# A change to a kernel

A Trainium2 kernel in Tile. Each change is traced through the code before it is run; then its result is given, and at the end why.

## The inputs

The reference program's inputs, by name, type and shape:

~~~text
L0_attn_a_x: float32 [16, 256, 128]
L0_attn_a_w_in: float32 [384, 128]
L0_attn_a_b_in: float32 [384]
L0_attn_a_w_out: float32 [128, 128]
L0_attn_a_b_out: float32 [128]
L0_attn_b_W_x: float32 [128, 96]
L0_attn_b_W_dt: float32 [64, 128]
L0_attn_b_b_dt: float32 [128]
L0_attn_b_A_log: float32 [128, 16]
L0_attn_b_D: float32 [128]
L0_attn_b_W_out: float32 [128, 128]
L0_attn_b_b_out: float32 [128]
L0_ffn_gate_w: float32 [128, 8]
L0_ffn_w1: float32 [8, 128, 512]
L0_ffn_w2: float32 [8, 512, 128]
~~~

## The kernel

This version passes the check below. Lines that stand in the diff are not repeated here, as marked.

~~~python
from contextlib import ExitStack
import concourse.bass as bass
import concourse.tile as tile
from concourse import mybir
from concourse.bass import ts
from concourse.masks import make_identity
from concourse._compat import with_exitstack
F32 = mybir.dt.float32
BF16 = mybir.dt.bfloat16
I32 = mybir.dt.int32
U32 = mybir.dt.uint32
AF = mybir.ActivationFunctionType
ALU = mybir.AluOpType
AX = mybir.AxisListType
PSUM = bass.MemoryType.PSUM
P = 128
L = 256
TB = 512
NSEQ = TB // L
NTT = TB // P
NGR = 2
SL = 256
BIG = 3.0e38
RSQRT = float(0x5F3759DF)
@with_exitstack
def tile_layers(
    ctx: ExitStack,
    tc: tile.TileContext,
    xT: bass.AP,
    wvT: bass.AP,
    bv: bass.AP,
    woT: bass.AP,
    bo: bass.AP,
    w_x: bass.AP,
    w_dt: bass.AP,
    b_dt: bass.AP,
    a_log: bass.AP,
    d_skip: bass.AP,
    w_so: bass.AP,
    b_so: bass.AP,
    gate_w: bass.AP,
    w1: bass.AP,
    w2: bass.AP,
    outT: bass.AP,
):
    nc = tc.nc
    NTOK = xT.shape[1]
    NE, _, FF = w1.shape
    NFC = FF // P
    R = w_dt.shape[0]
    NS = a_log.shape[1]
    GT = NTOK // NGR
    GB = GT // TB
# ... lines 54 to 87 stand in the diff
    bdt_s = load("bdt_s", [P, 1], b_dt, nc.scalar)
    na_s = load("na_s", [P, NS], a_log, nc.scalar)
    dsk_s = load("dsk_s", [P, 1], d_skip, nc.scalar)
    wso_s = load("wso_s", [P, P], w_so, nc.scalar)
# ... lines 92 to 106 stand in the diff
        channel_multiplier=-1,
    )
    rank = const.tile([P, GN, NE], F32, tag="rank", name="rank")
    for e in range(NE):
        nc.gpsimd.memset(rank[:, :, e : e + 1], float(NE - e))
    tcarry = filled("tcarry", [P, NE, GN], 1.0)
    nc.gpsimd.memset(tcarry[:, :, 0:1], 0.0)
    tileno = const.tile([1, NJ, NE], F32, tag="tileno", name="tileno")
    nc.gpsimd.iota(
# ... lines 116 to 153 stand in the diff
    nc.vector.tensor_copy(bow, bo_s.to_broadcast([P, P]))
    matmul(pb[:, 0:P], bvw, wo_s, True, False)
    matmul(pb[:, 0:P], bow, ident, False, True)
# ... lines 157 to 175 stand in the diff
        )
        for _ in range(3):
# ... lines 178 to 241 stand in the diff
        ohs, tops = [], []
        for i in range(2):
            top, at, oh = small(f"top{i}", 1), small(f"at{i}", 1), small(f"oh{i}")
            nc.vector.tensor_reduce(top, lg, AX.X, ALU.max)
            nc.vector.tensor_tensor(oh, lg, wide(top), ALU.is_equal)
            nc.vector.tensor_tensor(oh, oh, rank, ALU.mult)
            nc.vector.tensor_reduce(at, oh, AX.X, ALU.max)
            nc.vector.tensor_tensor(oh, rank, wide(at), ALU.is_equal)
            if i == 0:
                rest = small("rest")
                nc.vector.scalar_tensor_tensor(rest, oh, -BIG, lg, ALU.mult, ALU.add)
                lg = rest
            ohs.append(oh)
# ... lines 255 to 265 stand in the diff
            cum.rearrange("p e t -> p (e t)"), tcarry.rearrange("p e t -> p (e t)"),
            tot.rearrange("p e t -> p (e t)"), 0.0, ALU.mult, ALU.add,
        )
        ni = by_expert("ni", 1, I32)
        nc.vector.tensor_scalar(ni, cum[:, :, GN - 1 : GN], float(SL - 1), None, ALU.add)
        nc.vector.tensor_scalar(ni, ni, 8, None, ALU.arith_shift_right)
        nt, ends = by_expert("nt", 1), by_expert("ends", 1)
        nc.vector.tensor_copy(nt, ni)
        nc.vector.tensor_tensor_scan(
# ... lines 275 to 329 stand in the diff
            e = nc.sync.value_load(s["eji"][0:1, j : j + 1], min_val=0, max_val=NE - 1)
            w1t = fp.tile([P, FF], F32, tag="w1t", name=f"w1t{n}")
            nc.sync.dma_start(out=w1t, in_=w1[bass.ds(e, 1)].rearrange("o d f -> d (o f)"))
            w2t = fp.tile([P, NFC, P], F32, tag="w2t", name=f"w2t{n}")
# ... lines 334 to 542 stand in the diff
    from concourse.bass_utils import run_bass_kernel_spmd
    a = {k.removeprefix("L0_"): np.asarray(v) for k, v in inputs.items()}
    x = a["attn_a_x"]
    b, l, d = x.shape
    heads = 16
    wv = a["attn_a_w_in"].reshape(heads, 3, d // heads, d)[:, 2].reshape(d, d)
    bv = a["attn_a_b_in"].reshape(heads, 3, d // heads)[:, 2].reshape(d, 1)
    laid = {
        "xT": x.reshape(b * l, d).T,
        "wvT": wv.T,
        "bv": bv,
        "woT": a["attn_a_w_out"].T,
        "bo": a["attn_a_b_out"].reshape(d, 1),
        "w_x": a["attn_b_W_x"],
        "w_dt": a["attn_b_W_dt"],
        "b_dt": a["attn_b_b_dt"].reshape(d, 1),
        "a_log": a["attn_b_A_log"],
        "d_skip": a["attn_b_D"].reshape(d, 1),
        "w_so": a["attn_b_W_out"],
        "b_so": a["attn_b_b_out"].reshape(d, 1),
        "gate_w": a["ffn_gate_w"],
        "w1": a["ffn_w1"],
        "w2": a["ffn_w2"],
    }
    nc = bacc.Bacc("TRN2", target_bir_lowering=False, num_devices=1)
    arrays, args = {}, []
    for name, v in laid.items():
        v = np.ascontiguousarray(v)
        arrays[f"in_{name}"] = v
        args.append(
            nc.dram_tensor(f"in_{name}", v.shape, mybir.dt.from_np(v.dtype), kind="ExternalInput").ap()
        )
    args.append(nc.dram_tensor("out_T", (d, b * l), F32, kind="ExternalOutput").ap())
    with tile.TileContext(nc) as tc:
        tile_layers(tc, *args)
    r = run_bass_kernel_spmd(nc, [arrays], core_ids=[0])
    return np.ascontiguousarray(r.results[0]["out_T"].T).reshape(b, l, d)
~~~

## The check

Each version is built for the chip and then run in the instruction-level simulator with its race detector on. The run must end, and the outputs must be finite and agree with the reference within bounds. A version can fail by a data race, a semaphore race, a deadlock, NaN or inf, wrong values, a read of memory that it has not written, or a refusal by the build. The simulator fills memory that was never written with NaN and refuses most reads of bytes that still belong to an earlier tile. Tile gives a tile its slot at its first write; tiles of one tag take their slots in the order in which the code first writes them, while other ready work may be reordered; a deadlock over slots is found when the kernel is built. The race detector takes semaphore waits and drains, with what follows from them, as order. Queue order serves between TensorE's matmuls and transposes, except in the row-tile case below; on another engine it does not order a compute instruction's write after an earlier compute instruction's read, whatever the distance. It also counts as data races, when nothing orders them, two engines on one PSUM bank and 32-partition quadrant, reads included; two matmuls from different row tiles of one tiling mode into one bank and quadrant; and two Pool instructions in which different Q7 cores both read or both write the same 16 partitions, the cores being counted from each operand's start partition. A wait on an engine's compute instruction covers its earlier compute instructions. Most reads of SBUF or PSUM bytes last written under another tensor's name are refused, padding included.

## Change 1, to the kernel above

~~~diff
--- before.py
+++ after.py
@@ -54,34 +54,32 @@
     GN = GT // P
     NJ = (2 * GT + NE * (SL - 1)) // SL
     SC = SL // P
+    W = P + 1
+    NSL = NJ * SL
     const = ctx.enter_context(tc.tile_pool(name="const", bufs=1))
     res = ctx.enter_context(tc.tile_pool(name="res", bufs=2))
     wk = ctx.enter_context(tc.tile_pool(name="wk", bufs=2))
-    sm = ctx.enter_context(tc.tile_pool(name="sm", bufs=1))
+    sm = ctx.enter_context(tc.tile_pool(name="sm", bufs=2))
     fp = ctx.enter_context(tc.tile_pool(name="fp", bufs=3))
     sp = ctx.enter_context(tc.tile_pool(name="sp", bufs=2))
-    ps_h = ctx.enter_context(tc.tile_pool(name="ps_h", bufs=2, space=PSUM))
-    ps_y = ctx.enter_context(tc.tile_pool(name="ps_y", bufs=1, space=PSUM))
-    ps_t = ctx.enter_context(tc.tile_pool(name="ps_t", bufs=2, space=PSUM))
-    ps_b = ctx.enter_context(tc.tile_pool(name="ps_b", bufs=2, space=PSUM))
-    ps_s = ctx.enter_context(tc.tile_pool(name="ps_s", bufs=1, space=PSUM))
+    ps = ctx.enter_context(tc.tile_pool(name="ps", bufs=1, space=PSUM))
     def matmul(out, lhsT, rhs, start=True, stop=True):
         nc.tensor.matmul(out=out, lhsT=lhsT, rhs=rhs, start=start, stop=stop)
-    def bank(pool, tag, name, shape=(P, TB)):
-        return pool.tile(list(shape), F32, tag=tag, name=name)
+    def bank(tag, name, shape=(P, TB)):
+        return ps.tile(list(shape), F32, tag=tag, name=name)
     def load(name, shape, src, engine):
         t = const.tile(shape, F32, tag=name, name=name)
         engine.dma_start(out=t, in_=src)
         return t
+    def load_x(b):
+        t = wk.tile([P, TB], F32, tag="xT", name=f"xT_{b}", bufs=4)
+        nc.sync.dma_start(out=t, in_=xT[:, ts(b, TB)])
+        return t
     wv_s = load("wv_s", [P, P], wvT, nc.scalar)
     wo_s = load("wo_s", [P, P], woT, nc.scalar)
+    xT_s = {b: load_x(b) for b in range(4)}
     bv_s = load("bv_s", [P, 1], bv, nc.scalar)
     bo_s = load("bo_s", [P, 1], bo, nc.scalar)
-    xT_s = []
-    for b in range(NTOK // TB):
-        t = wk.tile([P, TB], F32, tag="xT", name=f"xT_{b}", bufs=3)
-        nc.sync.dma_start(out=t, in_=xT[:, ts(b, TB)])
-        xT_s.append(t)
     gw_s = load("gw_s", [P, NE], gate_w, nc.scalar)
     wx_s = load("wx_s", [P, R + 2 * NS], w_x, nc.scalar)
     wdt_s = load("wdt_s", [R, P], w_dt, nc.scalar)
@@ -92,15 +90,17 @@
     bso_s = load("bso_s", [P, 1], b_so, nc.scalar)
     ident = const.tile([P, P], F32, tag="ident", name="ident")
     make_identity(nc, ident)
-    def filled(name, shape, value, dtype=F32, engine=None):
+    def filled(name, shape, value, dtype=F32):
         t = const.tile(shape, dtype, tag=name, name=name)
-        (engine or nc.gpsimd).memset(t, value)
+        nc.gpsimd.memset(t, value)
         return t
-    one_c = filled("one_c", [P, 1], 1.0)
-    lneps = filled("lneps", [P, 1], 13.815510557964274)
-    ones_l = filled("ones_l", [P, L], 1.0)
+    ones_d = filled("ones_d", [P, P], 1.0 / P)
+    blank = filled("blank", [P, SC, W], 0.0)
+    nc.gpsimd.iota(
+        blank[:, :, P : P + 1].bitcast(U32), pattern=[[1, SC], [0, 1]], base=2 * GT,
+        channel_multiplier=SC,
+    )
     onesb = filled("onesb", [P, P], 1.0, BF16)
-    ones_d = filled("ones_d", [P, P], 1.0 / P)
     before = const.tile([P, P], BF16, tag="before", name="before")
     nc.gpsimd.affine_select(
         out=before, in_=onesb, pattern=[[1, P]], compare_op=ALU.is_gt, fill=0.0, base=0,
@@ -116,38 +116,42 @@
         tileno, pattern=[[1, NJ], [0, NE]], base=0, channel_multiplier=0,
         allow_small_or_imprecise_dtypes=True,
     )
-    sel = const.tile([96, 2 * NS, P], BF16, tag="sel", name="sel")
-    for q in range(3):
-        nc.vector.tensor_copy(
-            sel[32 * q : 32 * q + 32],
-            ident[:32, :32].unsqueeze(2).to_broadcast([32, 2 * NS, P]),
+    goal = const.tile([P, 2, GN], U32, tag="goal", name="goal")
+    nc.gpsimd.iota(goal, pattern=[[1, 2], [2 * P, GN]], base=0, channel_multiplier=2)
+    one_c = filled("one_c", [P, 1], 1.0)
+    lneps = filled("lneps", [P, 1], 13.815510557964274)
+    ones_l = filled("ones_l", [P, L], 1.0)
+    decay = []
+    for i in range(2):
+        t = const.tile([P, 2, NSEQ, L], F32, tag=f"decay{i}", name=f"decay{i}")
+        nc.gpsimd.memset(t[:, :, :, 0:1], 0.0)
+        decay.append(t)
+    slots = [
+        [tc.dram_tile([NSL, W], F32, name=f"slots{k}_{g}") for k in range(2)] for g in range(NGR)
+    ]
+    ys = [tc.dram_tile([2 * GT + SL, P], F32, name=f"ys_{g}") for g in range(NGR)]
+    def clear(g, k):
+        nc.sync.dma_start(
+            out=slots[g][k - 1].rearrange("(j p c) w -> p j (c w)", p=P, c=SC),
+            in_=blank.rearrange("p c w -> p (c w)").unsqueeze(1).to_broadcast([P, NJ, SC * W]),
         )
-    ZW = NJ * SC * P // 16
-    zero = filled("zero", [P, ZW], 0.0)
-    slots, yslots = [], []
-    for g in range(NGR):
-        s = tc.dram_tile([NJ * SL, P], F32, name=f"slots_{g}")
-        view = s.rearrange("(p r) d -> p (r d)", p=P)
-        for k in range(16):
-            nc.gpsimd.dma_start(out=view[:, ts(k, ZW)], in_=zero)
-        slots.append(s)
-        yslots.append(tc.dram_tile([NJ * SL, P], F32, name=f"yslots_{g}"))
-    pt = bank(ps_t, "t", "wvt_p")
+    clear(0, 1)
+    pt = bank("t", "wvt_p")
     nc.tensor.transpose(pt[:, 0:P], wv_s, ident)
     wv_t = wk.tile([P, P], F32, tag="wtmp", name="wv_t")
     nc.vector.tensor_copy(wv_t, pt[:, 0:P])
-    pw = bank(ps_t, "t", "watt_p")
+    pw = bank("h", "watt_p")
     matmul(pw[:, 0:P], wv_t, wo_s)
     wvo = wk.tile([P, P], F32, tag="wtmp", name="wvo")
     nc.vector.tensor_copy(wvo, pw[:, 0:P])
     centre = wk.tile([P, P], F32, tag="wtmp", name="centre")
-    nc.vector.tensor_tensor(centre, ident, ones_d, ALU.subtract)
-    pw = bank(ps_t, "t", "wcen_p")
+    nc.gpsimd.tensor_tensor(centre, ident, ones_d, ALU.subtract)
+    pw = bank("t", "wcen_p")
     matmul(pw[:, 0:P], centre, wvo)
     iw = const.tile([P, 2, P], F32, tag="iw", name="iw")
-    nc.vector.tensor_copy(iw[:, 0, :], ident)
+    nc.gpsimd.tensor_copy(iw[:, 0, :], ident)
     nc.vector.tensor_copy(iw[:, 1, :], pw[:, 0:P])
-    pb = bank(ps_t, "t", "batt_p")
+    pb = bank("h", "batt_p")
     bvw = wk.tile([P, P], F32, tag="wtmp", name="bvw")
     nc.vector.tensor_copy(bvw, bv_s.to_broadcast([P, P]))
     bow = wk.tile([P, P], F32, tag="wtmp", name="bow")
@@ -157,19 +161,20 @@
     batt = const.tile([P, P], F32, tag="batt", name="batt")
     nc.vector.tensor_copy(batt, pb[:, 0:P])
     st = [dict() for _ in range(NGR)]
-    def rows(g, tag, bufs=None):
-        return res.tile([P, GN, P], F32, tag=tag, name=f"{tag}_{g}", bufs=bufs)
+    for g in range(NGR):
+        st[g]["x"] = res.tile([P, GN, P], F32, tag="x", name=f"x_{g}")
+        st[g]["stats"] = res.tile([P, GN, 6], F32, tag="stats", name=f"stats_{g}")
+    def rows(tag, name):
+        return res.tile([P, GN, P], F32, tag=tag, name=name, bufs=3)
     def rstd_of(stats, n, name):
-        def small(tag, dtype=F32):
-            return sm.tile([P, n], dtype, tag=f"{tag}{n}", name=f"{tag}_{name}", bufs=2)
-        mean, d, m2, v = small("mean"), small("dif"), small("m2"), small("var")
-        nc.vector.tensor_tensor(mean, stats[:, :, 1], stats[:, :, 4], ALU.add)
-        nc.vector.tensor_scalar(mean, mean, 0.5, None, ALU.mult)
+        def small(tag):
+            return sm.tile([P, n], F32, tag=f"{tag}{n}", name=f"{tag}_{name}")
+        mean, d, v = small("mean"), small("dif"), small("var")
         nc.vector.tensor_tensor(d, stats[:, :, 1], stats[:, :, 4], ALU.subtract)
-        nc.vector.tensor_tensor(m2, stats[:, :, 2], stats[:, :, 5], ALU.add)
+        nc.vector.tensor_tensor(v, stats[:, :, 2], stats[:, :, 5], ALU.add)
         nc.vector.scalar_tensor_tensor(d, d, 0.25, d, ALU.mult, ALU.mult)
-        nc.vector.tensor_scalar(m2, m2, 1.0 / P, 1e-5, ALU.mult, ALU.add)
-        nc.vector.tensor_tensor(v, m2, d, ALU.add)
+        nc.vector.tensor_scalar(v, v, 1.0 / P, 1e-5, ALU.mult, ALU.add)
+        nc.vector.tensor_tensor(v, v, d, ALU.add)
         r, t = small("rstd"), small("rt")
         nc.vector.tensor_scalar(
             r.bitcast(I32), v.bitcast(I32), -0.5, RSQRT, ALU.mult, ALU.add
@@ -178,64 +183,80 @@
             nc.vector.tensor_tensor(t, r, r, ALU.mult)
             nc.vector.scalar_tensor_tensor(t, t, -0.5, v, ALU.mult, ALU.mult)
             nc.vector.scalar_tensor_tensor(r, t, 1.5, r, ALU.add, ALU.mult)
-        return mean, r
-    def normalize(out, x, stats, lo, n, name):
+        nc.vector.tensor_tensor(mean, stats[:, :, 1], stats[:, :, 4], ALU.add)
+        nc.vector.scalar_tensor_tensor(mean, mean, -0.5, r, ALU.mult, ALU.mult)
+        return r, mean
+    def statistics(g, lo, n):
         for t in range(lo, lo + n):
-            nc.vector.bn_stats(out=stats[:, t, :], in_=x[:, t, :])
-        mean, r = rstd_of(stats[:, lo : lo + n, :], n, name)
+            nc.vector.bn_stats(out=st[g]["stats"][:, t, :], in_=st[g]["x"][:, t, :])
+    def normalize(out, g, lo, n, r, m):
         for t in range(n):
-            nc.vector.tensor_scalar(
-                out[:, lo + t, :], x[:, lo + t, :], mean[:, t : t + 1], r[:, t : t + 1],
-                ALU.subtract, ALU.mult,
+            nc.scalar.activation(
+                out[:, t, :], st[g]["x"][:, lo + t, :], AF.Identity,
+                bias=m[:, t : t + 1], scale=r[:, t : t + 1],
             )
-    def transposed(x, lo, name):
-        pt = bank(ps_t, "t", name)
+    def transposed(x, lo, tag, name):
+        pt = bank(tag, name)
         for t in range(NTT):
             nc.tensor.transpose(pt[:, ts(t, P)], x[:, lo + t, :], ident)
         return pt
-    def attention(g, b):
+    def attention(g, half):
         s = st[g]
-        if b == 0:
-            s["x"], s["xn"] = rows(g, "x"), rows(g, "xn")
-            s["stats"] = res.tile([P, GN, 6], F32, tag="stats", name=f"stats_{g}")
-        xt = xT_s[g * GB + b]
+        n = 2 * NTT
+        lo = half * n
         pas = []
-        for k in range(NTT // 2):
-            pa = bank(ps_h, "h", f"pa_{g}_{b}_{k}", [P, 2, 2, P])
-            for i in range(2):
-                matmul(pa[:, i], xt[:, ts(2 * k + i, P)], iw)
+        for i in range(2):
+            b = g * GB + 2 * half + i
+            if b + 4 < NTOK // TB and b not in xT_s:
+                xT_s[b] = load_x(b)
+            xt = xT_s.pop(b)
+            pa = bank("BC"[i], f"pa_{b}", [P, NTT, 2, P])
+            for t in range(NTT):
+                matmul(pa[:, t], xt[:, ts(t, P)], iw)
             pas.append(pa)
-        sts = sm.tile([P, NTT, 6], F32, tag="sts", name=f"sts_{g}_{b}", bufs=2)
-        for t in range(NTT):
-            nc.vector.bn_stats(out=sts[:, t, :], in_=pas[t // 2][:, t % 2, 0, :])
-        _, r = rstd_of(sts, NTT, f"a{g}_{b}")
-        lo = b * NTT
-        for t in range(NTT):
-            x = s["x"][:, lo + t, :]
+            if b + 4 < NTOK // TB:
+                xT_s[b + 4] = load_x(b + 4)
+        yield
+        sts = sm.tile([P, n, 6], F32, tag="sts", name=f"sts_{g}_{half}")
+        for t in range(n):
+            nc.vector.bn_stats(out=sts[:, t, :], in_=pas[t // NTT][:, t % NTT, 0, :])
+        r, _ = rstd_of(sts, n, f"a{g}_{half}")
+        for t in range(n):
             nc.vector.scalar_tensor_tensor(
-                x, pas[t // 2][:, t % 2, 1, :], r[:, t : t + 1], batt, ALU.mult, ALU.add
+                s["x"][:, lo + t, :], pas[t // NTT][:, t % NTT, 1, :], r[:, t : t + 1], batt,
+                ALU.mult, ALU.add,
             )
-        for k in range(NTT // 2):
-            x = s["x"][:, lo + 2 * k : lo + 2 * k + 2, :]
-            nc.vector.tensor_tensor(x, x, pas[k][:, :, 0, :], ALU.add)
-        gate(g, b, 1)
-    def gate(g, b, k):
+        for i in range(2):
+            x = s["x"][:, lo + i * NTT : lo + (i + 1) * NTT, :]
+            nc.vector.tensor_tensor(x, x, pas[i][:, :, 0, :], ALU.add)
+        yield
+        yield from gate(g, half, 1)
+    def gate(g, half, k):
         s = st[g]
-        if b == 0:
+        n = 2 * NTT
+        lo = half * n
+        if half == 0:
             s["lg"] = res.tile([P, GN, NE], F32, tag="lg", name=f"lg{k}_{g}")
-        lo = b * NTT
-        normalize(s["xn"], s["x"], s["stats"], lo, NTT, f"f{k}_{g}_{b}")
-        pt = transposed(s["xn"], lo, f"xnT{k}_{g}_{b}")
-        xnT = wk.tile([P, TB], F32, tag="xnT", name=f"xnTs{k}_{g}_{b}")
-        nc.scalar.copy(xnT, pt)
-        lp = bank(ps_b, "bc", f"lp{k}_{g}_{b}", [P, NTT, NE])
-        for t in range(NTT):
-            matmul(lp[:, t, :], xnT[:, ts(t, P)], gw_s)
-        nc.scalar.copy(s["lg"][:, lo : lo + NTT, :], lp)
+            s["xn"] = rows("u", f"xn{k}_{g}")
+        statistics(g, lo, n)
+        r, m = rstd_of(s["stats"][:, lo : lo + n, :], n, f"f{k}_{g}_{half}")
+        for i in range(2):
+            at = lo + i * NTT
+            normalize(s["xn"][:, at : at + NTT, :], g, at, NTT, r[:, ts(i, NTT)], m[:, ts(i, NTT)])
+            yield
+            pt = transposed(s["xn"], at, "t", f"xnT{k}_{g}_{half}_{i}")
+            xnT = wk.tile([P, TB], F32, tag="xnT", name=f"xnTs{k}_{g}_{half}_{i}")
+            nc.scalar.copy(xnT, pt)
+            yield
+            lp = bank("t", f"lp{k}_{g}_{half}_{i}", [P, NTT, NE])
+            for t in range(NTT):
+                matmul(lp[:, t, :], xnT[:, ts(t, P)], gw_s)
+            nc.vector.tensor_copy(s["lg"][:, at : at + NTT, :], lp)
+            yield
     def route(g, k):
         s = st[g]
         def small(tag, width=NE, dtype=F32):
-            return sm.tile([P, GN, width], dtype, tag=tag, name=f"{tag}{k}_{g}", bufs=2)
+            return sm.tile([P, GN, width], dtype, tag=tag, name=f"{tag}{k}_{g}")
         def wide(t):
             return t.to_broadcast([P, GN, NE])
         lg = s["lg"]
@@ -255,11 +276,15 @@
             tops.append(top)
         both = small("both", dtype=BF16)
         nc.vector.tensor_tensor(both, ohs[0], ohs[1], ALU.add)
-        pc = bank(ps_b, "bc", f"pc{k}_{g}", [P, 2, GN, NE])
+        pc = bank("s", f"pc{k}_{g}", [P, 2, GN, NE])
         matmul(pc[:, 0], before, both)
         matmul(pc[:, 1], onesb, both)
+        yield
+        p1, p2 = small("p1", 1), small("p2", 1)
+        nc.vector.tensor_tensor(p2, tops[1], tops[0], ALU.subtract)
+        nc.scalar.activation(p2, p2, AF.Exp)
         def by_expert(tag, width=GN, dtype=F32):
-            return sm.tile([P, NE, width], dtype, tag=tag, name=f"{tag}{k}_{g}", bufs=2)
+            return sm.tile([P, NE, width], dtype, tag=tag, name=f"{tag}{k}_{g}")
         tot, cum = by_expert("tot"), by_expert("cum")
         nc.vector.tensor_copy(tot, pc[:, 1].rearrange("p t e -> p e t"))
         nc.vector.tensor_tensor_scan(
@@ -275,55 +300,66 @@
             ends.rearrange("p e o -> p (e o)"), ones_l[:, :NE],
             nt.rearrange("p e o -> p (e o)"), 0.0, ALU.mult, ALU.add,
         )
-        over = sm.tile([1, NJ, NE], F32, tag="over", name=f"over{k}_{g}", bufs=2)
-        nc.vector.tensor_tensor(
-            over, ends[0:1].rearrange("p e o -> p o e").to_broadcast([1, NJ, NE]), tileno, ALU.is_le
-        )
-        ej = sm.tile([1, NJ], F32, tag="ej", name=f"ej{k}_{g}", bufs=2)
-        nc.vector.tensor_reduce(ej, over, AX.X, ALU.add)
-        eji = sm.tile([1, NJ], I32, tag="eji", name=f"eji{k}_{g}", bufs=2)
-        nc.vector.tensor_scalar(eji, ej, float(NE - 1), None, ALU.min)
-        s["eji"] = eji
-        nc.vector.tensor_tensor(ends, ends, nt, ALU.subtract)
+        starts = by_expert("starts", 1)
+        nc.vector.tensor_tensor(starts, ends, nt, ALU.subtract)
         nc.vector.tensor_tensor(cum, cum, tot, ALU.subtract)
         off = by_expert("off")
         nc.vector.scalar_tensor_tensor(
-            off, ends.to_broadcast([P, NE, GN]), float(SL), cum, ALU.mult, ALU.add
+            off, starts.to_broadcast([P, NE, GN]), float(SL), cum, ALU.mult, ALU.add
         )
         slot = small("slot")
         nc.vector.tensor_tensor(slot, pc[:, 0], off.rearrange("p e t -> p t e"), ALU.add)
-        idx = []
+        s["idx"] = []
         for i in range(2):
             m, f, u = small("m"), small("sf", 1), small(f"idx{i}", 1, U32)
             nc.vector.tensor_tensor(m, ohs[i], slot, ALU.mult)
             nc.vector.tensor_reduce(f, m, AX.X, ALU.add)
             nc.vector.tensor_copy(u, f)
-            idx.append(u)
-        s["idx"] = idx
-        p1, p2 = small("p1", 1), small("p2", 1)
-        nc.vector.tensor_tensor(p2, tops[1], tops[0], ALU.subtract)
-        nc.scalar.activation(p2, p2, AF.Exp)
+            s["idx"].append(u)
         nc.vector.tensor_scalar(p1, p2, 1.0, None, ALU.add)
         nc.vector.reciprocal(p1, p1)
         nc.vector.tensor_tensor(p2, p2, p1, ALU.mult)
         s["p"] = (p1, p2)
-    def dispatch(g, k):
+        yield
+        over = sm.tile([1, NJ, NE], F32, tag="over", name=f"over{k}_{g}")
+        ej = sm.tile([1, NJ], F32, tag="ej", name=f"ej{k}_{g}")
+        s["eji"] = sm.tile([1, NJ], I32, tag="eji", name=f"eji{k}_{g}")
+        def tile_experts():
+            nc.vector.tensor_tensor(
+                over, ends[0:1].rearrange("p e o -> p o e").to_broadcast([1, NJ, NE]), tileno,
+                ALU.is_le,
+            )
+            nc.vector.tensor_reduce(ej, over, AX.X, ALU.add)
+            nc.vector.tensor_scalar(s["eji"], ej, float(NE - 1), None, ALU.min)
+        key = f"in{k}_{g}"
+        for b in range(GB):
+            lo = b * NTT
+            for i in range(2):
+                r = wk.tile([P, NTT, W], F32, tag="row", name=f"row{k}_{g}_{b}_{i}", bufs=4)
+                nc.vector.tensor_tensor(
+                    r[:, :, 0:P], s["xn"][:, lo : lo + NTT, :],
+                    s["p"][i][:, lo : lo + NTT, :].to_broadcast([P, NTT, P]), ALU.mult,
+                )
+                nc.vector.tensor_copy(
+                    r[:, :, P : P + 1].bitcast(U32), goal[:, i, lo : lo + NTT].unsqueeze(2)
+                )
+                for t in range(NTT):
+                    inst = nc.gpsimd.indirect_dma_start(
+                        out=slots[g][k - 1],
+                        out_offset=bass.IndirectOffsetOnAxis(ap=s["idx"][i][:, lo + t, :], axis=0),
+                        in_=r[:, t, :],
+                        in_offset=None,
+                    )
+                    tc.declare_no_dep(inst.ins, group=key, reason="a slot has one token")
+                    tc.add_to_no_dep_group(key, inst.ins)
+                    if t % 2:
+                        yield
+            if b == 0:
+                tile_experts()
+    def experts(g, k, alone):
         s = st[g]
-        key = f"scatter{k}_{g}"
-        for t in range(GN):
-            for i in range(2):
-                inst = nc.gpsimd.indirect_dma_start(
-                    out=slots[g],
-                    out_offset=bass.IndirectOffsetOnAxis(ap=s["idx"][i][:, t, :], axis=0),
-                    in_=s["xn"][:, t, :],
-                    in_offset=None,
-                )
-                tc.declare_no_dep(inst.ins, group=key, reason="a slot has one token")
-                tc.add_to_no_dep_group(key, inst.ins)
-    def experts(g, k):
-        s = st[g]
-        xin = slots[g].rearrange("(j p c) d -> j p c d", p=P, c=SC)
-        yout = yslots[g].rearrange("(j p c) d -> j p c d", p=P, c=SC)
+        xin = slots[g][k - 1].rearrange("(j p c) w -> j p c w", p=P, c=SC)
+        key = f"out{k}_{g}"
         live = {}
         def fetch(j):
             n = f"{k}_{g}_{j}"
@@ -334,209 +370,327 @@
             nc.sync.dma_start(
                 out=w2t, in_=w2[bass.ds(e, 1)].rearrange("o (c p) d -> p (o c) d", p=P)
             )
-            xs = fp.tile([P, SC, P], F32, tag="xs", name=f"xs{n}")
+            xs = fp.tile([P, SC, W], F32, tag="xs", name=f"xs{n}", bufs=5)
             nc.sync.dma_start(out=xs, in_=xin[j])
             live[j] = dict(w1=w1t, w2=w2t, xs=xs)
         def enter(j):
             v, n = live[j], f"{k}_{g}_{j}"
-            pt = bank(ps_t, "t", f"xsT{n}", [P, SL])
+            pt = bank("t", f"xsT{n}", [P, SL])
             for c in range(SC):
-                nc.tensor.transpose(pt[:, ts(c, P)], v["xs"][:, c, :], ident)
-            v["xsT"] = fp.tile([P, SL], F32, tag="xsT", name=f"xsTs{n}")
-            nc.vector.tensor_copy(v["xsT"], pt)
-        def up(j):
+                nc.tensor.transpose(pt[:, ts(c, P)], v["xs"][:, c, 0:P], ident)
+            v["xsT"] = fp.tile([P, SL], F32, tag="xsT", name=f"xsTs{n}", bufs=2)
+            if alone:
+                nc.vector.tensor_copy(v["xsT"], pt)
+            else:
+                nc.scalar.copy(v["xsT"], pt)
+        def up(j, half):
             v, n = live[j], f"{k}_{g}_{j}"
-            v["h"] = []
-            for half in range(NFC // 2):
-                ph = bank(ps_h, "h", f"ph{n}_{half}", [P, 2, SL])
-                for i in range(2):
-                    matmul(ph[:, i], v["w1"][:, ts(2 * half + i, P)], v["xsT"])
-                h = fp.tile([P, 2, SL], F32, tag="h", name=f"h{n}_{half}", bufs=4)
+            if half == 0:
+                v["h"] = fp.tile([P, NFC, SL], F32, tag="h", name=f"h{n}", bufs=2)
+            if not alone:
+                ph = bank("h", f"ph{n}_{half}", [P, 2, SL])
+            elif half == 0:
+                v["ph"] = bank("BC"[j % 2], f"ph{n}", [P, NFC, SL])
+                ph = v["ph"][:, 0:2]
+            else:
+                ph = v["ph"][:, 2:4]
+            for i in range(2):
+                matmul(ph[:, i], v["w1"][:, ts(2 * half + i, P)], v["xsT"])
+            h = v["h"][:, 2 * half : 2 * half + 2]
+            if alone and half:
+                nc.vector.tensor_scalar(h, ph, 0.0, None, ALU.max)
+            else:
                 nc.scalar.activation(h, ph, AF.Relu)
-                v["h"].append(h)
-        def down(j):
+        def down(j, half):
             v, n = live[j], f"{k}_{g}_{j}"
-            py = bank(ps_y, "y", f"py{n}", [P, SL])
-            for c in range(NFC):
-                matmul(py, v["w2"][:, c, :], v["h"][c // 2][:, c % 2], c == 0, c == NFC - 1)
-            v["yT"] = fp.tile([P, SL], F32, tag="yT", name=f"yT{n}")
-            nc.scalar.copy(v["yT"], py)
+            if half == 0:
+                v["py"] = bank("y", f"py{n}", [P, SL])
+            for c in (2 * half, 2 * half + 1):
+                matmul(v["py"], v["w2"][:, c, :], v["h"][:, c], c == 0, c == NFC - 1)
+            if half:
+                v["yT"] = fp.tile([P, SL], F32, tag="yT", name=f"yT{n}", bufs=2)
+                nc.scalar.copy(v["yT"], v["py"])
         def leave(j):
             v, n = live.pop(j), f"{k}_{g}_{j}"
-            pt = bank(ps_t, "t", f"yr{n}", [P, SC, P])
+            pt = bank("t" if not alone else "h", f"yr{n}", [P, SC, P])
             for c in range(SC):
                 nc.tensor.transpose(pt[:, c], v["yT"][:, ts(c, P)], ident)
             yr = fp.tile([P, SC, P], F32, tag="yr", name=f"yrs{n}")
-            nc.vector.tensor_copy(yr, pt)
-            nc.sync.dma_start(out=yout[j], in_=yr)
+            if alone:
+                nc.vector.tensor_copy(yr, pt)
+            else:
+                nc.scalar.copy(yr, pt)
+            for c in range(SC):
+                inst = nc.gpsimd.indirect_dma_start(
+                    out=ys[g],
+                    out_offset=bass.IndirectOffsetOnAxis(
+                        ap=v["xs"][:, c, P : P + 1].bitcast(U32), axis=0
+                    ),
+                    in_=yr[:, c, :],
+                    in_offset=None,
+                )
+                tc.declare_no_dep(inst.ins, group=key, reason="a row has one slot, or no reader")
+                tc.add_to_no_dep_group(key, inst.ins)
         fetch(0)
         fetch(1)
         enter(0)
-        for j in range(NJ + 1):
+        up(0, 0)
+        yield
+        up(0, 1)
+        yield
+        for j in range(NJ):
             if j + 2 < NJ:
                 fetch(j + 2)
             if j + 1 < NJ:
                 enter(j + 1)
-            if j < NJ:
-                up(j)
+            yield
             if j >= 1:
                 leave(j - 1)
-            if j < NJ:
-                down(j)
-    def combine(g, k, b):
-        s = st[g]
-        for t in range(b * NTT, b * NTT + NTT):
-            x = s["x"][:, t, :]
-            for i in range(2):
-                y = wk.tile([P, P], F32, tag="yg", name=f"yg{k}_{g}_{t}_{i}", bufs=8)
-                nc.gpsimd.indirect_dma_start(
-                    out=y,
-                    out_offset=None,
-                    in_=yslots[g],
-                    in_offset=bass.IndirectOffsetOnAxis(ap=s["idx"][i][:, t, :], axis=0),
-                )
-                nc.vector.scalar_tensor_tensor(
-                    x, y, s["p"][i][:, t, :], x, ALU.mult, ALU.add
-                )
+            yield
+            if j + 1 < NJ:
+                up(j + 1, 0)
+            yield
+            down(j, 0)
+            yield
+            if j + 1 < NJ:
+                up(j + 1, 1)
+            yield
+            down(j, 1)
+            yield
+        leave(NJ - 1)
+        yield
+    def collect(g, k, b):
+        y = wk.tile([P, NTT, 2, P], F32, tag="yy", name=f"yy{k}_{g}_{b}")
+        nc.sync.dma_start(
+            out=y.rearrange("p t i d -> p t (i d)"),
+            in_=ys[g][0 : 2 * GT].rearrange("(t p i) d -> p t (i d)", p=P, i=2)[
+                :, b * NTT : (b + 1) * NTT
+            ],
+        )
+        x = st[g]["x"][:, b * NTT : (b + 1) * NTT, :]
+        nc.vector.tensor_tensor(x, x, y[:, :, 0, :], ALU.add)
+        nc.vector.tensor_tensor(x, x, y[:, :, 1, :], ALU.add)
+    sel = const.tile([96, 2 * NS, P], BF16, tag="sel", name="sel")
+    def mixer_weights():
+        for q in range(3):
+            nc.gpsimd.tensor_copy(
+                sel[32 * q : 32 * q + 32],
+                ident[:32, :32].unsqueeze(2).to_broadcast([32, 2 * NS, P]),
+            )
+        nc.scalar.activation(na_s, na_s, AF.Exp)
+        nc.vector.tensor_scalar(ha_s, na_s, -0.5, None, ALU.mult)
+        nc.vector.tensor_scalar(na_s, na_s, -1.0, None, ALU.mult)
+        pt = bank("t", "wxr_p")
+        nc.tensor.transpose(pt[0:R, 0:P], wx_s[:, 0:R], ident)
+        wxr = wk.tile([R, P], F32, tag="wtmp", name="wxr")
+        nc.vector.tensor_copy(wxr, pt[0:R, 0:P])
+        pw = bank("t", "wd_p")
+        matmul(pw[:, 0:P], wxr, wdt_s)
+        nc.vector.tensor_copy(wd_s, pw[:, 0:P])
+        nc.vector.tensor_scalar(wsd_s, wso_s, dsk_s, None, ALU.mult)
+        nc.vector.tensor_scalar(wso_s, wso_s, 0.5, None, ALU.mult)
     ha_s = const.tile([P, NS], F32, tag="ha_s", name="ha_s")
-    nc.scalar.activation(na_s, na_s, AF.Exp)
-    nc.vector.tensor_scalar(ha_s, na_s, -0.5, None, ALU.mult)
-    nc.vector.tensor_scalar(na_s, na_s, -1.0, None, ALU.mult)
-    pt = bank(ps_t, "t", "wxr_p")
-    nc.tensor.transpose(pt[0:R, 0:P], wx_s[:, 0:R], ident)
-    wxr = wk.tile([R, P], F32, tag="wtmp", name="wxr")
-    nc.vector.tensor_copy(wxr, pt[0:R, 0:P])
-    pw = bank(ps_t, "t", "wd_p")
-    matmul(pw[:, 0:P], wxr, wdt_s)
     wd_s = const.tile([P, P], F32, tag="wd_s", name="wd_s")
-    nc.vector.tensor_copy(wd_s, pw[:, 0:P])
     wsd_s = const.tile([P, P], F32, tag="wsd_s", name="wsd_s")
-    nc.vector.tensor_scalar(wsd_s, wso_s, dsk_s, None, ALU.mult)
-    nc.vector.tensor_scalar(wso_s, wso_s, 0.5, None, ALU.mult)
-    decay = []
-    for i in range(3):
-        t = const.tile([P, NSEQ, L], F32, tag=f"decay{i}", name=f"decay{i}")
-        nc.gpsimd.memset(t[:, :, 0:1], 0.0)
-        decay.append(t)
     def before_ssm(g):
         s = st[g]
-        def wide(tag, bufs=1):
-            return sp.tile([P, GB, TB], F32, tag=tag, name=f"{tag}_{g}", bufs=bufs)
-        s["u"], s["delta"], s["pieces"] = wide("u", 2), wide("delta", 2), []
-        z = wide("z")
-        lt = s["xn"].rearrange("p (b t) d -> p b (t d)", b=GB)
         for b in range(GB):
-            lo = b * NTT
-            normalize(s["xn"], s["x"], s["stats"], lo, NTT, f"s_{g}_{b}")
-            pt = transposed(s["xn"], lo, f"uT_{g}_{b}")
-            u = s["u"][:, b, :]
-            nc.scalar.copy(u, pt)
-            dp = bank(ps_t, "t", f"dp_{g}_{b}")
-            matmul(dp, wd_s, u)
-            nc.scalar.activation(s["delta"][:, b, :], dp, AF.Relu, bias=bdt_s)
-            nc.scalar.activation(z[:, b, :], dp, AF.Abs, bias=bdt_s)
-            bc = bank(ps_b, "bc", f"bcr_{g}_{b}", [2 * NS, TB])
-            matmul(bc, wx_s[:, R : R + 2 * NS], u)
-            pcs = sp.tile([96, TB], BF16, tag="pieces", name=f"pieces_{g}_{b}", bufs=GB + 2)
-            r1 = sp.tile([2 * NS, TB], F32, tag="r1", name=f"r1_{g}_{b}", bufs=1)
-            p2 = sp.tile([2 * NS, TB], BF16, tag="p2", name=f"p2_{g}_{b}", bufs=1)
-            nc.scalar.copy(pcs[0:32], bc)
-            nc.vector.tensor_tensor(r1, bc, pcs[0:32], ALU.subtract)
-            nc.scalar.copy(p2, r1)
-            nc.vector.tensor_tensor(pcs[64:96], r1, p2, ALU.subtract)
-            nc.scalar.copy(pcs[32:64], p2)
-            s["pieces"].append(pcs)
-        nc.scalar.activation(z, z, AF.Exp, scale=-1.0)
-        nc.scalar.activation(lt, z, AF.Ln, bias=one_c)
-        d = s["delta"]
-        nc.gpsimd.tensor_tensor(d, d, lt, ALU.add)
-        nc.vector.tensor_scalar(lt, z, 1.0, -1.0, ALU.add, ALU.add)
-        nc.gpsimd.tensor_tensor(z, z, lt, ALU.subtract)
-        nc.gpsimd.tensor_tensor(d, d, z, ALU.add)
-    def ssm(g, b):
+            collect(g, 1, b)
+            statistics(g, b * NTT, NTT)
+            yield
+        r, m = rstd_of(s["stats"], GN, f"s_{g}")
+        u_all = rows("u", f"u_{g}")
+        s["u"] = u_all.rearrange("p (b t) d -> p b (t d)", b=GB)
+        s["delta"] = sp.tile([P, GB, TB], F32, tag="delta", name=f"delta_{g}")
+        s["pieces"] = []
+        yield
+        for b2 in range(GB // 2):
+            z = sp.tile([P, 2, TB], F32, tag="z", name=f"z_{g}_{b2}", bufs=1)
+            lt = sp.tile([P, 2, TB], F32, tag="lt", name=f"lt_{g}_{b2}", bufs=1)
+            for i in range(2):
+                b = 2 * b2 + i
+                lo = b * NTT
+                xn = wk.tile([P, NTT, P], F32, tag="xnT", name=f"xns_{g}_{b}")
+                normalize(xn, g, lo, NTT, r[:, lo : lo + NTT], m[:, lo : lo + NTT])
+                yield
+                pt = transposed(xn, 0, "t", f"uT_{g}_{b}")
+                u = s["u"][:, b, :]
+                nc.scalar.copy(u, pt)
+                yield
+                dp = bank("t", f"dp_{g}_{b}")
+                matmul(dp, wd_s, u)
+                nc.scalar.activation(s["delta"][:, b, :], dp, AF.Relu, bias=bdt_s)
+                nc.scalar.activation(z[:, i, :], dp, AF.Abs, bias=bdt_s)
+                yield
+                bc = bank("t", f"bcr_{g}_{b}", [2 * NS, TB])
+                matmul(bc, wx_s[:, R : R + 2 * NS], u)
+                pcs = sp.tile([96, TB], BF16, tag="pieces", name=f"pieces_{g}_{b}", bufs=GB + 2)
+                r1 = sp.tile([2 * NS, TB], F32, tag="r1", name=f"r1_{g}_{b}", bufs=1)
+                p2 = sp.tile([2 * NS, TB], BF16, tag="p2", name=f"p2_{g}_{b}", bufs=1)
+                nc.scalar.copy(pcs[0:32], bc)
+                nc.vector.tensor_tensor(r1, bc, pcs[0:32], ALU.subtract)
+                nc.scalar.copy(p2, r1)
+                nc.vector.tensor_tensor(pcs[64:96], r1, p2, ALU.subtract)
+                nc.scalar.copy(pcs[32:64], p2)
+                s["pieces"].append(pcs)
+                yield
+            nc.scalar.activation(z, z, AF.Exp, scale=-1.0)
+            nc.scalar.activation(lt, z, AF.Ln, bias=one_c)
+            d = s["delta"][:, 2 * b2 : 2 * b2 + 2, :]
+            nc.gpsimd.tensor_tensor(d, d, lt, ALU.add)
+            nc.vector.tensor_scalar(lt, z, 1.0, -1.0, ALU.add, ALU.add)
+            nc.gpsimd.tensor_tensor(z, z, lt, ALU.subtract)
+            nc.gpsimd.tensor_tensor(d, d, z, ALU.add)
+            yield
+    def ssm(g):
         s = st[g]
-        u, delta, pcs = s["u"][:, b, :], s["delta"][:, b, :], s["pieces"][b]
-        later = sp.tile([P, NSEQ, L + 1], F32, tag="later", name=f"later_{g}_{b}")
-        nc.gpsimd.memset(later[:, :, L : L + 1], 0.0)
-        for q in range(NSEQ):
+        pairs = [(b, n) for b in range(GB) for n in range(0, NS, 2)]
+        blocks, live = {}, {}
+        def begin(b):
+            delta, u = s["delta"][:, b, :], s["u"][:, b, :]
+            later = sp.tile([P, NSEQ, L + 1], F32, tag="later", name=f"later_{g}_{b}")
+            nc.gpsimd.memset(later[:, :, L : L + 1], 0.0)
+            for q in range(NSEQ):
+                nc.vector.tensor_tensor_scan(
+                    later[:, q, 0:L][:, ::-1], ones_l, delta[:, ts(q, L)][:, ::-1], 0.0,
+                    ALU.mult, ALU.add,
+                )
+            du = sp.tile([P, TB], F32, tag="du", name=f"du_{g}_{b}")
+            nc.gpsimd.tensor_tensor(du, delta, u, ALU.mult)
+            blocks[b] = dict(later=later, du=du, delta=delta.rearrange("p (s l) -> p s l", l=L))
+        def curves(i):
+            b, n = pairs[i]
+            v = blocks[b]
+            a = decay[i % 2]
+            th = sp.tile([P, 2, TB], F32, tag="th", name=f"th_{g}_{b}_{n}", bufs=3)
+            for k in range(2):
+                nc.scalar.activation(
+                    a[:, k, :, 1:L], v["delta"][:, :, 1:L], AF.Exp, scale=na_s[:, n + k : n + k + 1]
+                )
+                nc.scalar.activation(
+                    th[:, k, :].rearrange("p (s l) -> p s l", l=L), v["later"][:, :, 1 : L + 1],
+                    AF.Tanh, bias=lneps, scale=ha_s[:, n + k : n + k + 1],
+                )
+            live[i] = dict(a=a, th=th)
+        def spread(i, tag, off):
+            b, n = pairs[i]
+            p = bank(tag, f"{tag}_{g}_{b}_{n}", [P, 2, TB])
+            for k in range(2):
+                matmul(p[:, k, :], sel[:, off + n + k, :], s["pieces"][b])
+            live[i][tag] = p
+        def weigh(i):
+            b, n = pairs[i]
+            v = live[i]
+            v["w"] = sp.tile([P, 2, TB], F32, tag="w", name=f"w_{g}_{b}_{n}")
+            du = blocks[b]["du"].unsqueeze(1).to_broadcast([P, 2, TB])
+            nc.vector.tensor_tensor(v["w"], du, v["B"], ALU.mult)
+        def scan(i):
+            v = live[i]
+            w = v["w"].rearrange("p k t -> p (k t)")
             nc.vector.tensor_tensor_scan(
-                later[:, q, 0:L][:, ::-1], ones_l, delta[:, ts(q, L)][:, ::-1], 0.0,
-                ALU.mult, ALU.add,
+                w, v["a"].rearrange("p k s l -> p (k s l)"), w, 0.0, ALU.mult, ALU.add
             )
-        du = sp.tile([P, TB], F32, tag="du", name=f"du_{g}_{b}")
-        nc.gpsimd.tensor_tensor(du, delta, u, ALU.mult)
-        so = bank(ps_s, "so", f"so_{g}_{b}")
-        matmul(so, wsd_s, u, True, False)
-        dv = delta.rearrange("p (s l) -> p s l", l=L)
-        def tmp(tag, bufs=3):
-            return sp.tile([P, TB], F32, tag=tag, name=f"{tag}_{g}_{b}_{n}", bufs=bufs)
-        for n in range(NS):
-            a = decay[n % 3]
+        def read(i):
+            v = live[i]
+            nc.vector.scalar_tensor_tensor(v["th"], v["th"], 1.0, v["C"], ALU.add, ALU.mult)
+            nc.gpsimd.tensor_tensor(v["th"], v["th"], v["w"], ALU.mult)
+        def add(i):
+            b, n = pairs[i]
+            v = live.pop(i)
+            if n == 0:
+                blocks[b]["so"] = bank("s", f"so_{g}_{b}")
+                matmul(blocks[b]["so"], wsd_s, s["u"][:, b, :], True, False)
+            for k in range(2):
+                matmul(blocks[b]["so"], wso_s, v["th"][:, k, :], False, n + k == NS - 1)
+        def end(b):
+            so = blocks.pop(b)["so"]
+            sos = sp.tile([P, NTT, P], F32, tag="sos", name=f"sos_{g}_{b}")
             nc.scalar.activation(
-                a[:, :, 1:L], dv[:, :, 1:L], AF.Exp, scale=na_s[:, n : n + 1]
+                sos.rearrange("p t d -> p (t d)"), so, AF.Identity, bias=bso_s
             )
-            th = tmp("th")
-            nc.scalar.activation(
-                th.rearrange("p (s l) -> p s l", l=L), later[:, :, 1 : L + 1], AF.Tanh,
-                bias=lneps, scale=ha_s[:, n : n + 1],
-            )
-            bp = bank(ps_b, "bc", f"bp_{g}_{b}_{n}")
-            matmul(bp, sel[:, n, :], pcs)
-            w = tmp("w")
-            nc.vector.tensor_tensor(w, du, bp, ALU.mult)
-            h = tmp("hs")
-            nc.vector.tensor_tensor_scan(
-                h, a.rearrange("p s l -> p (s l)"), w, 0.0, ALU.mult, ALU.add
-            )
-            cp = bank(ps_b, "bc", f"cp_{g}_{b}_{n}")
-            matmul(cp, sel[:, NS + n, :], pcs)
-            nc.vector.scalar_tensor_tensor(th, th, 1.0, cp, ALU.add, ALU.mult)
-            q = tmp("q")
-            nc.gpsimd.tensor_tensor(q, h, th, ALU.mult)
-            matmul(so, wso_s, q, False, n == NS - 1)
-        sos = sp.tile([P, NTT, P], F32, tag="sos", name=f"sos_{g}_{b}")
-        nc.scalar.activation(
-            sos.rearrange("p t d -> p (t d)"), so, AF.Identity, bias=bso_s
+            yield
+            pt = transposed(sos, 0, "t", f"soT_{g}_{b}")
+            x = s["x"][:, b * NTT : b * NTT + NTT, :]
+            nc.vector.tensor_tensor(x, x, pt.rearrange("p (t d) -> p t d", d=P), ALU.add)
+            yield
+            if b % 2:
+                yield from gate(g, b // 2, 2)
+        tails = []
+        N = len(pairs)
+        begin(0)
+        curves(0)
+        spread(0, "B", 0)
+        spread(0, "C", NS)
+        weigh(0)
+        for i in range(N):
+            b, n = pairs[i]
+            if n == NS - 4 and b + 1 < GB:
+                begin(b + 1)
+            if i + 1 < N:
+                curves(i + 1)
+                spread(i + 1, "B", 0)
+            yield
+            scan(i)
+            if tails:
+                next(tails[0], None)
+            if i >= 1:
+                add(i - 1)
+                if pairs[i - 1][1] == NS - 2:
+                    tails = [end(pairs[i - 1][0])]
+            yield
+            read(i)
+            if i + 1 < N:
+                spread(i + 1, "C", NS)
+            yield
+            if i + 1 < N:
+                weigh(i + 1)
+            if tails:
+                next(tails[0], None)
+            yield
+        for t in tails:
+            yield from t
+        add(N - 1)
+        yield from end(GB - 1)
+    def finish(g):
+        for b in range(GB):
+            collect(g, 2, b)
+            pt = transposed(st[g]["x"], b * NTT, "th"[b % 2], f"oT_{g}_{b}")
+            o = wk.tile([P, TB], F32, tag="xnT", name=f"oTs_{g}_{b}")
+            nc.scalar.copy(o, pt)
+            nc.sync.dma_start(out=outT[:, ts(g * GB + b, TB)], in_=o)
+            yield
+    def together(main, side=None, rate=1.0):
+        due = 0.0
+        for _ in main:
+            due += rate
+            while side is not None and due >= 1.0:
+                next(side, None)
+                due -= 1.0
+    def chain(*gens):
+        for gen in gens:
+            yield from gen
+    def do(f, *a):
+        f(*a)
+        yield
+    E = mybir.EngineType
+    with tc.manual_schedule(engines={E.PE, E.DVE, E.Activation, E.SP}):
+        together(chain(attention(0, 0), attention(0, 1)))
+        together(route(0, 1), chain(do(clear, 1, 1), attention(1, 0), attention(1, 1)), 1.0)
+        together(
+            experts(0, 1, True),
+            chain(route(1, 1), do(mixer_weights), do(clear, 0, 2), do(clear, 1, 2)), 0.5,
         )
-        pt = transposed(sos, 0, f"soT_{g}_{b}")
-        x = s["x"][:, b * NTT : b * NTT + NTT, :]
-        nc.vector.tensor_tensor(x, x, pt.rearrange("p (t d) -> p t d", d=P), ALU.add)
-    def finish(g, b):
-        pt = transposed(st[g]["x"], b * NTT, f"oT_{g}_{b}")
-        o = wk.tile([P, TB], F32, tag="oT", name=f"oTs_{g}_{b}")
-        nc.scalar.copy(o, pt)
-        nc.sync.dma_start(out=outT[:, ts(g * GB + b, TB)], in_=o)
-    for g in range(NGR):
-        for b in range(GB):
-            attention(g, b)
-        route(g, 1)
-        dispatch(g, 1)
-    experts(0, 1)
-    for b in range(GB):
-        combine(0, 1, b)
-    before_ssm(0)
-    for b in range(GB):
-        ssm(0, b)
-        gate(0, b, 2)
-    route(0, 2)
-    dispatch(0, 2)
-    experts(1, 1)
-    for b in range(GB):
-        combine(1, 1, b)
-    before_ssm(1)
-    for b in range(GB):
-        ssm(1, b)
-        gate(1, b, 2)
-    experts(0, 2)
-    for b in range(GB):
-        combine(0, 2, b)
-        finish(0, b)
-    route(1, 2)
-    dispatch(1, 2)
-    experts(1, 2)
-    for b in range(GB):
-        combine(1, 2, b)
-        finish(1, b)
+        e1 = experts(1, 1, False)
+        together(before_ssm(0), e1, 1.0)
+        together(ssm(0), e1, 1.0)
+        together(e1)
+        together(before_ssm(1), route(0, 2), 1.0)
+        e2 = experts(0, 2, False)
+        together(ssm(1), e2, 1.1)
+        together(e2)
+        together(route(1, 2), finish(0), 0.3)
+        together(experts(1, 2, True))
+        together(finish(1))
 def kernel(**inputs):
     import numpy as np
     import concourse.bacc as bacc
~~~

### Trace

**Step 1. Inventory.**
- Setup: five PSUM pools become one, `ps` at `bufs=1` (tags t, h, B, C, s, y). `sm` goes to `bufs=2`. `load_x` prefetches four xT tiles.
- Constants: new `blank` (index column from `2 * GT`), `goal`, and two wide `decay` tiles. `slots[g][k-1]` rows get W = 129 words. `ys` has `2 * GT + SL` rows, and `clear` zeroes slots from `blank`. `centre` and `iw[:, 0]` move to Pool.
- `rstd_of`, `statistics`, `normalize`: rearranged, normalisation now on ScalarE.
- `attention`, `gate`, `route` become generators. The token scatter carries its destination row in column 128, and p is multiplied in before the experts.
- `experts`: output is scattered into `ys` by that column. `collect` replaces the gather.
- `mixer_weights`: `sel` copies move from VectorE to Pool. `ssm` takes states in pairs.
- The driver runs under `manual_schedule` for PE, DVE, Activation and SP. Pool stays free.

**Step 2. PSUM space.** `pa` is `[P, NTT, 2, P]` = 4×2×128×4 = 4096 B, two banks. B and C take 4 banks; t, h, s and y take 1 each, giving 8 of 8. Each `pa[:, t]` is 1 KiB and each `spread` slice is one whole bank, so no matmul crosses a bank. `py` accumulates alone in y and `so` alone in s, so no other `start` clears their bits.

**Step 3. Do tiles outlive the next tile of their tag?** Every t tile is copied out before its generator yields (`transposed` then copy, `lp`, `dp`, `bcr`), and h behaves the same. For B, `spread(i + 1, "B", 0)` follows `weigh(i)`; for C, `spread(i + 1, "C", NS)` follows `read(i)`. `th` holds i-1, i and i+1 in 3 slots. For s, the last `add` of block b sets `tails`, `next(tails[0], None)` at the end of that trip reads `so`, and the next block's `so` starts one trip later. `pc` crosses a yield, but none of route's partners touches s meanwhile. Tag u runs xn1_0, xn1_1, u_0, xn2_0, u_1, xn2_1 on 3 slots, and each third predecessor is finished. No slot cycle appears.

**Step 4. Do side generators finish?** Two halves of two blocks per group imply GB = 4 and GN = 16. `route` yields 2 + 4·4 = 18 times, and its first partner 1 + 8 + 8 = 17. `before_ssm` yields 4 + 1 + 2·9 = 23, enough for the 19 calls `route(0, 2)` needs. `finish` needs 4 calls, and 18·0.3 gives 5. `e1` and `e2` are drained by `together`. All complete.

**Step 5. Expert buffers.** At trip j, `fetch(j + 2)` takes the `w2t` slot of j-1, whose `down(j-1, 1)` is already issued. `xs` needs j-1 to j+2, four of 5. `xsT`, `h` and `yT` at 2 are met at j = 0, at a middle trip and at NJ-1, where the trailing `leave(NJ - 1)` closes.

**Step 6. SBUF.** Change per partition, in bytes: u +8192; xT +2048; `row` +8320; `yy` +8192; `yg` and `oT` -8192; sp -20480; decay +2048; blank, goal and removed `zero` about -300; `xs`, `xsT`, `yT` +160; sm about +900. The net is about +0.9 KiB. With NE = 8 and R = 8 assumed, the total is near 212,480 of about 212,800 bytes. It does not exceed the limit on those numbers.

**Step 7. Values.** Are the rows legal indices? `goal` gives 2·(128t + p) + i, matching `"(t p i) d -> p t (i d)"`. Padding gives 2GT + 2p + c, at most 2GT + 255, inside `ys`. ReLU without bias commutes with p > 0, so scaling before the experts is sound. `mean` becomes -mean·r, the right bias for `Identity`. Every `ys` row below 2GT is written before `collect`, and every slot by `clear`. The paired scan resets at each zeroed `decay` column. Nothing wrong here.

**Step 8. Are two `ys` scatters ever on the same row?** `key` is `out{k}_{g}`, and `tc.declare_no_dep` removes order among all its scatters. Row 2GT + 2p + c does not depend on j. With NE = 8, NJ = (4096 + 2040)//256 = 23, and evenly loaded experts use about 20 tiles, leaving the last ones wholly padding. For j = 21 and 22, both write rows 2GT to 2GT+255. Does a slot order them? `yr` has three buffers, so scatter 22 waits for 19, not 21. The instruction feeding scatter 22 depends on `py`, `h` and `xs`, not on scatter 21. The Trainium skill's DMA page states that DMAs through one engine are not ordered without the completion semaphore. The stated reason, "a row has one slot, or no reader", admits duplicate writes. No reader means no wrong value, but write against write on DRAM remains unordered.

Whether the detector resolves row addresses or exempts the group is not printed. The old scatter into `slots` had distinct rows, so it does not answer this.

**Step 9. `sel` on Pool.** `sel[32 * q : 32 * q + 32]` for q = 1 starts at partition 32, so core 0, counted from the operand's start, writes partitions 32–47. Full-height Pool writes, `decay` memsets or `iw[:, 0, :]`, have core 2 write 32–47. The copy depends only on `ident`, and a wait on that covers only earlier Pool work; the memsets and the `iw` copy come later. Pool is outside `manual_schedule`, and the copies are ready early, so they may stand right behind those writes. The Trainium skill's GPSIMD page says consecutive Pool instructions are no barrier between cores. By the check's own rule, unordered writes by different cores to the same 16 partitions count as a race, and no printed line says whether Tile orders them. If the copies stay late instead, the wait chain through `iw`, the route and a scatter covers the setup writes. The later `nc.gpsimd.tensor_tensor(d, d, lt, ALU.add)` then has no dependence on `sel`.

**Step 10. Weighing.** Slots, PSUM, loop counts and arithmetic hold. Two places may lack order: Pool's shifted `sel` copies, met first, and duplicate padding rows of `ys`. Both depend partly on detector and scheduler behaviour not printed, so a pass stays possible. The forecast is a data race.

Verdict before the run: it fails with a data race (chance of passing: 45 in 100).

### Result

The version failed with a data race.

~~~text
RaceCondition: Single-core race (core 0)
WRITE(ys_0_154) without proper synchronization with prior op WRITE(ys_0_154) that updates DMASW0_49 to 176, but this WRITE only waited on DMASW0_49 >= 160. Both are SDMA packets (numbered per (queue, engine) ring, over the whole run, in the order their producers registered them): prior is packet #80 on SWDGE queue 0 (qPoolDynamic) engine 13; current is packet #84 on SWDGE queue 0 (qPoolDynamic) engine 13: same ring (engine 13), but no packet from #80 up to (not including) #84 carries DMB or WB, and a bit on the later packet itself orders nothing before it. Remedy: DMB or WB on the earlier pack [cut]
Prior Instruction I-1526 :  PL DMACopy wait:S[DVE_49]>=392 out=[dt.float32@ys_0_154_set:[[128, 4352], [1, 128]]] in=[dt.float32@yrs1_0_8_1522_set:[[256, 128], [1, 128]], dt.uint32@xs1_0_8_1372_set+128:[[258, 128], [1, 1]], R[Pool_last_index_1524]] queue=qPoolDynamic mode=Copy oob_is_err=True cce_op=AluOpType.bypass single_packet=False ant_dge_precooked=False  update:S[DMASW0_49]+=16
Current Instruction I-1618 :  PL DMACopy wait:S[DVE_49]>=398 out=[dt.float32@ys_0_154_set:[[128, 4352], [1, 128]]] in=[dt.float32@yrs1_0_10_1614_set:[[256, 128], [1, 128]], dt.uint32@xs1_0_10_1466_set+128:[[258, 128], [1, 1]], R[Pool_last_index_1616]] queue=qPoolDynamic mode=Copy oob_is_err=True cce_op=AluOpType.bypass single_packet=False ant_dge_precooked=False  update:S[DMASW4_49]+=16
~~~

## Trying a fix

Step 8 found this fault. The prior write is I-1526, from yrs1_0_8, which raises DMASW0_49 to 176; the current one is I-1618, from yrs1_0_10, ordered only behind 160. Both index columns start at +128, so c = 0, and padding in both tiles names row 2 * GT + 2p. The remedy text is cut.

~~~diff
--- before.py
+++ after.py
@@ -360,5 +360,4 @@
         s = st[g]
         xin = slots[g][k - 1].rearrange("(j p c) w -> j p c w", p=P, c=SC)
-        key = f"out{k}_{g}"
         live = {}
         def fetch(j):
@@ -422,5 +421,5 @@
                 nc.scalar.copy(yr, pt)
             for c in range(SC):
-                inst = nc.gpsimd.indirect_dma_start(
+                nc.gpsimd.indirect_dma_start(
                     out=ys[g],
                     out_offset=bass.IndirectOffsetOnAxis(
@@ -430,6 +429,4 @@
                     in_offset=None,
                 )
-                tc.declare_no_dep(inst.ins, group=key, reason="a row has one slot, or no reader")
-                tc.add_to_no_dep_group(key, inst.ins)
         fetch(0)
         fetch(1)
~~~

Without the false exemption, Tile makes each scatter into ys wait for the completion of the one before, which orders writes to repeated padding rows; within one scatter every partition names its own row. The token scatters keep their exemption, since their slots are distinct. No tile or byte is added, and each new wait points backwards, so a slot cycle is unlikely. The main risk is a later hidden fault, such as the shifted sel copies of step 9 against later full-height Pool writes. Chance of passing: 72 in 100.

The patched version passed the check.

The pass confirms that ordering the `ys` scatters removes the race; the patched version was not run on a chip. The patch cures the fault but orders more than needed: scatters with distinct rows now wait too, so the overlap that `out{k}_{g}` allowed is given up. Another place to mend is the padding index: to give every tile dump rows of its own it would need the tile number in it, so `clear` could no longer broadcast one `blank` to every tile, and `ys` would have to be lengthened to match. The feared `sel` fault was not reported.

## Why change 1 failed

Under the check, a waived dependence is sound only if no two writes of the group that nothing else orders share a byte, dump rows included. Ring order does not help: the message itself says so, and the Trainium skill's DMA page orders two writes only through the completion semaphore. On a chip the unordered writes touch only rows at or above `2 * GT`, which `collect` never reads. Before change 1, `yout[j]` gave each tile its own rows.

The trace in hindsight. Step 8 decided it: "Row 2GT + 2p + c does not depend on j". Its example pair, 21 and 22, assumed NE = 8 and wholly empty tiles; the run met 8 and 10, since the unfilled part of a tile is enough. The runs settle its doubt: the group exempts nothing from the detector, and the token scatters, still exempt from Tile's order, pass on distinct rows, so row addresses are resolved.

Step 10 is false in ranking the "shifted `sel` copies, met first": the `ys` writes were reported first, and the patched version passes with `sel` still on Pool. Step 9's hazard was not reported in that build; where the copies stand was a guess, and the pass settles nothing for a chip.

Step 6's total rested on assumed NE and R, where the inputs list gives 8 and 64; its net of about 0.9 KiB recounts to about 0.8.

To carry over. When a scatter takes its row from data and its dependences are waived, check that filler entries also have distinct rows across all instructions of the group that nothing else orders; an unread dump row is still written twice.
